# A change to a kernel

A Trainium2 kernel in raw Bass. Each change is traced through the code before it is run; then its result is given, and at the end why.

## The inputs

From the reference program:

~~~python
kernel_name = 'mk_vit_tower_cls_d1_tok_img512_r4_04ffef'
~~~

The reference program's inputs, by name, type and shape:

~~~text
x: float32 [64, 2, 104, 104]
cls_tok: float32 [1, 1, 128]
L0_tok_gamma: float32 [10, 104, 104]
L0_tok_beta: float32 [10, 104, 104]
L0_tok_W: float32 [128, 10, 8, 8]
L0_tok_b: float32 [128]
L0_attn_x_mark_enc: float32 [32, 128, 4]
L0_attn_x_dec: float32 [32, 64, 128]
L0_attn_x_mark_dec: float32 [32, 64, 4]
L0_attn_edge_index: int32 [2, 1024]
L0_attn_W1: float32 [1, 4]
L0_attn_b1: float32 [4]
L0_attn_W2: float32 [4, 4]
L0_attn_b2: float32 [4]
L0_attn_Wp: float32 [128, 640]
L0_attn_bp: float32 [128]
L0_ffn_ln_g: float32 [128]
L0_ffn_ln_b: float32 [128]
L0_ffn_Wq: float32 [128, 128]
L0_ffn_Wk: float32 [128, 128]
L0_ffn_Wv: float32 [128, 128]
L0_ffn_Wo: float32 [128, 128]
L0_ffn_qn_g: float32 [64]
L0_ffn_kn_g: float32 [64]
L0_ffn_gate_W: float32 [128, 8]
L0_ffn_gate_b: float32 [8]
L0_ffn_W1: float32 [8, 128, 512]
L0_ffn_b1: float32 [8, 512]
L0_ffn_W2: float32 [8, 512, 128]
L0_ffn_b2: float32 [8, 128]
~~~

## The kernel

This version passes the check below. Parts that the changes do not touch are left out, as marked.

~~~python
from contextlib import ExitStack
import concourse.bass as bass
from concourse import mybir
F32 = mybir.dt.float32
F16 = mybir.dt.float16
I32 = mybir.dt.int32
ALU = mybir.AluOpType
ACT = mybir.ActivationFunctionType
AX = mybir.AxisListType
B, C, S = 64, 2, 104
HP, PATCH = 4, 8
NP = S // PATCH
FRAME = S + 2 * HP
NG1 = FRAME // PATCH
SHIFTS = 5
D = 128
TOK = NP * NP + 1
NB = 4
G = B // NB
T = NB * TOK
TH = T // 2
QC = TOK // 2
TILES = T // QC
H, DH = 2, 64
E, FF = 8, 512
CH = FF // D
SLOTS = E * CH
GATE_PARTS = ((0, 1), (1, 4), (4, E))
LAG = 3
NHID, NPART = 3, 4
EPS_TOK, EPS_LN, EPS_L2 = 1e-7, 1e-5, 1e-12
EDGES = 1024
EK = EDGES // 128
STAGE = E * FF // 2
AREA = 23800
LN2_SLOTS = {"cast": 0, "hx": 1, "hx_lo": 2}
GATE_SLOTS = {"turn": 1, "turned": 0}
QK_SLOTS = {"q": 5, "k": 7, "sums": 9, "root0": 9, "root1": 9, "root2": 10, "wide": 12, "cast": 14, "kn": 13}
EARLY_SLOTS = {"fix0": 4, "fix1": 5, "fix2": 7, "fix3": 8, "tok_hi": 10, "mean": 16, "dev": 15, "sq": 17,
               "var": 19, "root0": 19, "root1": 19, "root2": 20, "cast": 23, "xn": 22, "xn_lo": 23, "edges": 27,
               "relu0": 27, "relu1": 28, "relu2": 29, "relu3": 30}
RSQRT_SEED = 0x5F3759DF
W_ROW = 8
MASKED = -1e30
COUNT = C * SHIFTS * S * S
KP = C * PATCH * PATCH
R1, R0 = 4, 4
COL_B1, COL_TB, COL_BP, COL_LNG, COL_LNB, COL_CLS, COL_QN, COL_KN = 0, 32, 33, 34, 35, 36, 37, 38
PACK_A = {"gamma": SHIFTS * NP * NP, "conv_w": SHIFTS * D}
PACK_B = {"beta": SHIFTS * NP * NP, "cols": 39, "scal": 28, "wp": 5 * D, "wv_t": D, "wo": D,
          "wqk": 2 * D, "gate_w": E, "gate_b": E, "b2": E}
def vit_tower(nc, cells1, cells0, pack_a, pack_b, edge, w1, w2, out):
    with ExitStack() as ctx:
        def sb(name, shape, dt=F32):
            return ctx.enter_context(nc.sbuf_tensor(name, shape, dt))
        def sem(name):
            return ctx.enter_context(nc.semaphore(name))
        bank = [ctx.enter_context(nc.psum_tensor(f"pair{i}", [128, 2, 512], F32)) for i in range(4)]
# ... lines 59 to 61 left out
        def flat(pair):
            return pair[:, :, :].rearrange("p b n -> p (b n)")
        def halves(ps):
            return ps[:, :, 0:TH]
        def two(ap):
            return ap.rearrange("p (b n) -> p b n", b=2)
        ht = sb("ht", [128, B * TOK])
        ws = sb("ws", [128, 4 * SLOTS * D // 2])
        w1h, w1l, w2h, w2l = (ws[:, i * SLOTS * D // 2:(i + 1) * SLOTS * D // 2].bitcast(F16) for i in range(4))
# ... lines 71 to 83 left out
        area = sb("area", [128, AREA])
# ... lines 85 to 110 left out
        ROOTS = {"qk": slice(0, 4 * TILES), "ln1": slice(4 * TILES, 5 * TILES), "ln2": slice(5 * TILES, 6 * TILES)}
# ... lines 112 to 121 left out
        gate_dram = nc.dram_tensor("gate_scratch", (E, T), F32, kind="Internal").ap()
        at = [0]
        def take(n, whole=area):
            at[0] += n
            return whole[:, at[0] - n:at[0]]
        N1, N0 = NG1 * B, NP * B
        row1 = [take(N1) for _ in range(R1)]
        row0 = [take(N0) for _ in range(R0)]
        sq1 = [take(N1) for _ in range(2)]
        sum_x, sum_sq, rim_x, rim_sq = (take(N1) for _ in range(4))
        xg = [[take(N0) for _ in range(SHIFTS)] for _ in range(2)]
        assert at[0] <= AREA
        at[0] = 0
        oh = take(2 * EK * D // 2, stage_all).bitcast(F16)
        iota_f, adj_n, adj = (take(D, stage_all) for _ in range(3))
        assert at[0] <= STAGE
        at[0] = 0
        dev, sq, h1 = take(T), take(T), take(4 * T)
        sqk, fix = h1[:, 0:T], h1[:, T:T + NB * NP * NP]
        xh, qs, kb, sqq = (take(T) for _ in range(4))
        xh_h, xh_l = take(T // 2).bitcast(F16), take(T // 2).bitcast(F16)
        w_at = at[0]
        hid = [take(T) for _ in range(NHID)]
        hh = [take(T // 2).bitcast(F16) for _ in range(NPART)]
        hl = [take(T // 2).bitcast(F16) for _ in range(NPART)]
        gbc = take(E * T)
        vp = gbc[0:QC, 0:NB * 512]
        probs = gbc[0:QC, NB * 512:NB * (512 + 6 * QC)]
        assert NB * (512 + 6 * QC) <= (E - 1) * T
        tmp = [take(T) for _ in range(2)]
        pt = [take(6 * QC) for _ in range(2)]
        k_wide = take(TILES * 128)[0:QC, :]
        y32, acc = take(T), take(T)
        yh, yl = take(T // 2).bitcast(F16), take(T // 2).bitcast(F16)
        assert at[0] <= AREA, at[0]
        staged = [stage_all[:, :], area[:, w_at:w_at + STAGE], area[:, w_at + STAGE:w_at + 3 * STAGE]]
        consts_ready, pack_a_in, pack_b_in, edge_in = map(sem, ("consts_ready", "pack_a_in", "pack_b_in", "edge_in"))
        row1_in = [sem(f"row1_in{k}") for k in range(R1)]
        row0_in = [sem(f"row0_in{k}") for k in range(R0)]
        xsum_done, xsq_done, sqsum_done = map(sem, ("xsum_done", "xsq_done", "sqsum_done"))
        fix_step, fixed = map(sem, ("fix_step", "fixed"))
        whi_done, wlo_done, oh_step = map(sem, ("whi_done", "wlo_done", "oh_step"))
        w_in = [sem(f"w_in{k}") for k in range(3)]
        pe_prep, act_prep, dve_prep, pool_prep = map(sem, ("pe_prep", "act_prep", "dve_prep", "pool_prep"))
        stat_step, act_stat, pe_stat, mul_done = map(sem, ("stat_step", "act_stat", "pe_stat", "mul_done"))
        conv_done, tok_done = map(sem, ("conv_done", "tok_done"))
        mean_ps, dev_ready, sq_ready, var_ps = map(sem, ("mean_ps", "dev_ready", "sq_ready", "var_ps"))
        var_out, root_ready, root_step, root_cast = (
            {kind: sem(f"{n}_{kind}") for kind in ROOTS}
            for n in ("var_out", "root_ready", "root_step", "root_cast"))
        tokh_ready, tokl_ready, xn_ready, xnh_ready, xnl_ready = map(
            sem, ("tokh_ready", "tokl_ready", "xn_ready", "xnh_ready", "xnl_ready"))
        g_ps, h1_ready, gcn_ps, h2_ready = map(sem, ("g_ps", "h1_ready", "gcn_ps", "h2_ready"))
        mean2_ps, dev2_ready, sq2_ready, var2_ps = map(sem, ("mean2_ps", "dev2_ready", "sq2_ready", "var2_ps"))
        hx_ready, hxh_ready, hxl_ready, split_step = map(sem, ("hx_ready", "hxh_ready", "hxl_ready", "split_step"))
        q_ps, q_ready, k_ps, k_ready = map(sem, ("q_ps", "q_ready", "k_ps", "k_ready"))
        ss_ready, ss_ps, wide_ready, kn_ready = map(sem, ("ss_ready", "ss_ps", "wide_ready", "kn_ready"))
        vp_ps, vp_ready, score_ps, max_ready = map(sem, ("vp_ps", "vp_ready", "score_ps", "max_ready"))
        nb_ready, exp_ready, rs_ready, p_ready = map(sem, ("nb_ready", "exp_ready", "rs_ready", "p_ready"))
        pt_ps, pt_ready, pv_ps, y_ready = map(sem, ("pt_ps", "pt_ready", "pv_ps", "y_ready"))
        yh_ready, yl_ready = map(sem, ("yh_ready", "yl_ready"))
        logit_ps, lg_step, lge_ready, gate_step = map(sem, ("logit_ps", "lg_step", "lge_ready", "gate_step"))
        gt_ps, gt_ready, gate_out = map(sem, ("gt_ps", "gt_ready", "gate_out"))
        gate_in = [sem(f"gate_in{n}") for n in range(len(GATE_PARTS))]
        hid_ps_ready, hid_ready, hhi_act, hhi_dve = map(sem, ("hid_ps_ready", "hid_ready", "hhi_act", "hhi_dve"))
        hlo_ready, chunk_used, tmp_ready, acc_step = map(sem, ("hlo_ready", "chunk_used", "tmp_ready", "acc_step"))
        half_used, half_ready, out_done = map(sem, ("half_used", "half_ready", "out_done"))
        PREP_PE, PREP_ACT, PREP_DVE = 8, 9, 22
        def col(n):
            return cols[:, n:n + 1]
        def tokens(g):
            return two(ht[:, bass.ds(g * T, T)])
        SCORE = H * 3 * QC
        def score_at(h, c):
            return h * 3 * QC + c * QC, (c + 1) * QC
        def score_ps_at(b):
            return hid_ps[b // 2][0:QC, :, (b % 2) * 3 * QC:(b % 2 + 1) * 3 * QC]
        def hi_on_act(slot):
            return slot % CH > 0
        def his(g, slot):
            return g * (SLOTS - E) + len([n for n in range(slot) if hi_on_act(n)])
        def steps_in(slots, slot):
            return [step for step, n in slots.items() if n == slot]
        def conv_ps(p):
            return (fr_ps, eo_ps)[p % 2]
        block = ctx.enter_context(nc.Block())
        @block.sync
        def _(sp):
            def load1(a):
                if a >= R1:
                    sp.wait_ge(mul_done, SHIFTS * (a - R1 + 1))
                    sp.wait_ge(xsum_done, a - R1 + 2)
                    sp.wait_ge(xsq_done, a - R1 + 2)
                sp.dma_start(row1[a % R1], cells1[a]).then_inc(row1_in[a % R1], 16)
            def load0(p):
                if p >= R0:
                    sp.wait_ge(mul_done, SHIFTS * (p - R0 + 1))
                sp.dma_start(row0[p % R0], cells0[p]).then_inc(row0_in[p % R0], 16)
            load0(0)
            load1(1)
            load1(0)
            for p in range(1, NP):
                load1(p + 1)
                load0(p)
                if p == 1:
                    sp.dma_start(packs["pack_b"][:, :], pack_b).then_inc(pack_b_in, 16)
                if p == W_ROW:
                    sp.wait_ge(pe_prep, PREP_PE)
                    sp.wait_ge(dve_prep, PREP_DVE)
                    sp.dma_start(staged[0], w1[:, 0:STAGE]).then_inc(w_in[0], 16)
            sp.wait_ge(stat_step, 8)
            sp.dma_start(staged[1], w1[:, STAGE:2 * STAGE]).then_inc(w_in[1], 16)
            def gates(g, later=True):
                sp.wait_ge(gt_ready, g + 1)
                sp.dma_start(gate_dram, gt_t[:, :]).then_inc(gate_out, 16)
                sp.wait_ge(gate_out, 16 * (g + 1))
                if later:
                    sp.wait_ge(tmp_ready, g * E)
                for n, (e0, e1) in enumerate(GATE_PARTS):
                    sp.dma_start(gbc[:, e0 * T:e1 * T], gate_dram[e0:e1, :].rearrange("e t -> (e t)")
                                 .partition_broadcast(128)).then_inc(gate_in[n], 16)
            def store(g):
                sp.wait_ge(acc_step, E * (g + 1))
                sp.dma_start(out[:, bass.ds(g * T, T)], acc).then_inc(out_done, 16)
            sp.wait_ge(conv_done, NP)
            sp.dma_start(staged[2], w2).then_inc(w_in[2], 16)
            gates(0, later=False)
            with sp.Fori(1, G - 1) as g:
                store(g - 1)
                gates(g)
            store(G - 2)
            gates(G - 1)
            store(G - 1)
            sp.wait_ge(out_done, 16 * G)
        @block.gpsimd
        def _(pool):
            pool.memset(ident[:, :], 0.0).then_inc(pool_prep, 1)
            pool.memset(mask[:, :], 0.0).then_inc(pool_prep, 1)
            pool.memset(head_m[:, :], 0.0).then_inc(pool_prep, 1)
            pool.iota(iota_f, [[1, D]], base=0, channel_multiplier=0,
                      allow_small_or_imprecise_dtypes=True).then_inc(pool_prep, 1)
            pool.memset(mean_m[:, :], 1.0 / D).then_inc(pool_prep, 1)
            pool.memset(count_m[:, :], 1.0 / COUNT).then_inc(pool_prep, 1)
            for n, v in enumerate((EPS_TOK, EPS_LN, EPS_LN * EPS_LN, EPS_L2)):
                pool.memset(eps[:, n:n + 1], v).then_inc(pool_prep, 1)
            pool.wait_ge(pool_prep, 10)
            for h in range(H):
                pool.memset(head_m[h * DH:(h + 1) * DH, h * DH:(h + 1) * DH], 1.0).then_inc(pool_prep, 1)
            pool.wait_ge(pool_prep, 12)
            pool.affine_select(out=ident[:, :], in_=ident[:, :], compare_op=ALU.not_equal, fill=1.0,
                               base=0, pattern=[[-1, 128]], channel_multiplier=1).then_inc(pool_prep, 1)
            pool.affine_select(out=mask[:, :], in_=mask[:, :], compare_op=ALU.is_ge, fill=MASKED,
                               base=0, pattern=[[-1, QC]], channel_multiplier=1).then_inc(pool_prep, 1)
            pool.memset(mean_16[:, :], 1.0 / D).then_inc(pool_prep, 1)
            pool.wait_ge(pool_prep, 15)
            pool.tensor_copy(ident16[:, :], ident[:, :]).then_inc(pool_prep, 1)
            pool.wait_ge(pool_prep, 16)
            pool.tensor_copy(identb[:, :], ident[0:QC, 0:QC]).then_inc(consts_ready, 1)
            for a in range(NG1):
                pool.wait_ge(row1_in[a % R1], 16 * (a // R1 + 1))
                if a == 0:
                    pool.tensor_copy(sum_x, row1[0]).then_inc(xsum_done, 1)
                    pool.tensor_copy(rim_x, row1[0]).then_inc(xsum_done, 1)
                else:
                    pool.wait_ge(xsum_done, a + 1)
                    pool.tensor_tensor(sum_x, sum_x, row1[a % R1], ALU.add).then_inc(xsum_done, 1)
            pool.tensor_tensor(rim_x, rim_x, row1[NP % R1], ALU.add).then_inc(xsum_done, 1)
            def tokens_lo(g):
                pool.wait_ge(tokh_ready, g + 1)
                pool.tensor_tensor(two(part_l), tokens(g), two(part_h), ALU.subtract).then_inc(tokl_ready, 1)
            tokens_lo(0)
            for i in range(2 * E):
                part, first = (i * FF // STAGE, i * FF % STAGE) if i < E else (2, (i - E) * FF)
                pool.wait_ge(w_in[part], 16)
                hi, lo = (w1h, w1l) if i < E else (w2h, w2l)
                w, src = slice((i % E) * FF, (i % E + 1) * FF), staged[part][:, first:first + FF]
                pool.tensor_copy(hi[:, w], src).then_inc(whi_done, 1)
                pool.wait_ge(whi_done, i + 1)
                pool.tensor_tensor(lo[:, w], src, hi[:, w], ALU.subtract).then_inc(wlo_done, 1)
            tokens_lo(1)
            def weigh(g, later=True, ahead=True):
                for e in range(E):
                    pool.wait_ge(tmp_ready, g * E + e + 1)
                    if e == 0:
                        if later:
                            pool.wait_ge(out_done, 16 * g)
                        pool.tensor_tensor(two(acc), two(tmp[0]), tokens(g), ALU.add).then_inc(acc_step, 1)
                    else:
                        pool.wait_ge(acc_step, g * E + e)
                        pool.tensor_tensor(acc, acc, tmp[e % 2], ALU.add).then_inc(acc_step, 1)
                        if e == 1 and ahead:
                            tokens_lo(g + 2)
            weigh(0, later=False)
            with pool.Fori(1, G - 2) as g:
                weigh(g)
            weigh(G - 2, ahead=False)
            weigh(G - 1, ahead=False)
        @block.scalar
        def _(act):
            act.dma_start(packs["pack_a"][:, :], pack_a).then_inc(pack_a_in, 16)
            act.dma_start(edge_i[:, :], edge).then_inc(edge_in, 16)
            def prep_evac(p):
                if p == 2:
                    act.wait_ge(pe_prep, 1)
                    nc.scalar.activation(conv_u[:, :], hid_ps[0][:, 0, 0:NP * NP], ACT.Copy).then_inc(act_prep, 1)
                    nc.scalar.activation(conv_b[:, :], hid_ps[0][:, 1, 0:NP * NP], ACT.Identity,
                                         bias=col(COL_TB)).then_inc(act_prep, 1)
                    act.wait_ge(dve_prep, 1)
                    nc.scalar.activation(deg[:, 1:2], deg[:, 0:1], ACT.Sqrt).then_inc(act_prep, 1)
                if p == 4:
                    act.wait_ge(pe_prep, 4)
                    nc.scalar.activation(adj, hid_ps[0][:, 0, 0:128], ACT.Copy).then_inc(act_prep, 1)
                if p == 5:
                    act.wait_ge(pe_prep, 6)
                    nc.scalar.activation(gcn_c[:, :], hid_ps[0][:, 0, 128:129], ACT.Identity,
                                         bias=col(COL_BP)).then_inc(act_prep, 1)
                    nc.scalar.activation(wvo[:, 0:D], hid_ps[0][:, 1, 0:D], ACT.Copy).then_inc(act_prep, 1)
                    nc.scalar.activation(wvo[:, D:2 * D], hid_ps[1][:, 1, 0:D], ACT.Copy).then_inc(act_prep, 1)
                if p == 6:
                    act.wait_ge(pe_prep, 8)
                    nc.scalar.activation(att_b[:, 0:3], hid_ps[0][:, 0, 256:259], ACT.Copy).then_inc(act_prep, 1)
                    act.wait_ge(dve_prep, PREP_DVE)
                    nc.scalar.activation(att_b[:, 3:4], hid_ps[0][:, 0, 256:257], ACT.Identity,
                                         scale=gq[:, 1:2]).then_inc(act_prep, 1)
            def squares(a):
                act.wait_ge(row1_in[a % R1], 16 * (a // R1 + 1))
                if a == 0:
                    nc.scalar.activation(sum_sq, row1[0], ACT.Square).then_inc(xsq_done, 1)
                    nc.scalar.activation(rim_sq, row1[0], ACT.Square).then_inc(xsq_done, 1)
                    return
                if a >= 3:
                    act.wait_ge(sqsum_done, a - 2)
                nc.scalar.activation(sq1[a % 2], row1[a % R1], ACT.Square).then_inc(xsq_done, 1)
            def tokens_out(p):
                act.wait_ge(conv_done, p + 1)
                dst = ht[:, :].rearrange("p (b t) -> p t b", t=TOK)[:, 1 + p * NP:1 + (p + 1) * NP, :]
                nc.scalar.activation(dst, flat(conv_ps(p))[:, 0:N0].rearrange("p (j b) -> p j b", b=B),
                                     ACT.Copy).then_inc(tok_done, 1)
# ... lines 360 to 366 left out
            act.wait_ge(pack_b_in, 16)
            nc.scalar.activation(ht[:, :].rearrange("p (b t) -> p t b", t=TOK)[:, 0, :],
                                 col(COL_CLS).broadcast_to([128, B]), ACT.Copy).then_inc(tok_done, 1)
            act.wait_ge(stat_step, 15)
            nc.scalar.activation(stat[:, 5 * B:6 * B], stat[:, 4 * B:5 * B], ACT.Sqrt, bias=eps[:, 0:1]).then_inc(act_stat, 1)
            def var_evac(g, kind, ready, n, scale, at):
                act.wait_ge(ready, g + 1)
                nc.scalar.activation(root_in[:, ROOTS[kind]], fr_ps[0:QC, 0, 0:n], ACT.Identity,
                                     bias=eps[0:QC, at:at + 1], scale=scale).then_inc(var_out[kind], 1)
            def early(g, step):
                if step == "tok_hi":
                    act.wait_ge(fixed, NB * (g + 1))
                    nc.scalar.activation(two(part_h), tokens(g), ACT.Copy).then_inc(tokh_ready, 1)
                if step == "sq":
                    act.wait_ge(dev_ready, g + 1)
# ... lines 382 to 384 left out
                if step[:4] == "relu":
                    c = int(step[4])
                    act.wait_ge(g_ps, g + 1)
                    nc.scalar.activation(two(h1[:, c * T:(c + 1) * T]), halves(fr_ps), ACT.Relu,
                                         bias=scal[:, 4 + c:5 + c], scale=scal[:, c:c + 1]).then_inc(h1_ready, 1)
            def graph(g, step):
                if step == "sq2":
                    act.wait_ge(dev2_ready, g + 1)
                    nc.scalar.activation(sq, dev, ACT.Square).then_inc(sq2_ready, 1)
                if step == "var2":
                    var_evac(g, "ln2", var2_ps, TILES, 1.0 + EPS_LN, 2)
            def queries_keys(g, step):
                if step == "q":
                    act.wait_ge(q_ps, g + 1)
                    nc.scalar.activation(two(sqq), halves(fr_ps), ACT.Square, bias=att_b[:, 0:1]).then_inc(ss_ready, 1)
                    nc.scalar.activation(two(qs), halves(fr_ps), ACT.Identity, bias=att_b[:, 3:4],
                                         scale=gq[:, 1:2]).then_inc(q_ready, 1)
                if step == "k":
                    act.wait_ge(k_ps, g + 1)
                    nc.scalar.activation(two(sqk), halves(fr_ps), ACT.Square, bias=att_b[:, 1:2]).then_inc(ss_ready, 1)
                    nc.scalar.activation(two(kb), halves(fr_ps), ACT.Identity, bias=att_b[:, 1:2]).then_inc(k_ready, 1)
                if step == "sums":
                    var_evac(g, "qk", ss_ps, 4 * TILES, 1.0, 3)
# ... lines 408 to 412 left out
            def values_evac(g, b, later):
                act.wait_ge(vp_ps, g * NB + b + 1)
                if b == 0 and later:
                    act.wait_ge(tmp_ready, g * E - 1)
                nc.scalar.activation(vp[:, b * 512:(b + 1) * 512], hid_ps[b // 2][0:QC, b % 2, :],
                                     ACT.Copy).then_inc(vp_ready, 1)
            def exps(g, b):
                act.wait_ge(nb_ready, g * (NB // 2) + b // 2 + 1)
                for c in range(2):
                    for h in range(H):
                        n = 4 * b + 2 * c + h
                        o0, w = score_at(h, c)
                        nc.scalar.activation(probs[:, b * SCORE + o0:b * SCORE + o0 + w],
                                             score_ps_at(b)[:, h, c * QC:c * QC + w], ACT.Exp,
                                             bias=nbias[:, n:n + 1], scale=rq[:, n:n + 1],
                                             accum_out=sm[:, n:n + 1]).then_inc(exp_ready, 1)
            def y_evac(g, j):
                act.wait_ge(pv_ps, NB * g + 2 * (j + 1))
                nc.scalar.activation(y32[:, j * TH:(j + 1) * TH], hid_ps[0][:, j, 0:TH], ACT.Identity,
                                     bias=att_b[:, 2:3]).then_inc(y_ready, 1)
            def attention(g, later, ahead):
                for b in range(NB):
                    values_evac(g, b, later)
                for b in range(NB):
                    exps(g, b)
                y_evac(g, 0)
                if ahead:
                    graph(g + 1, "sq2")
                y_evac(g, 1)
                if ahead:
                    graph(g + 1, "var2")
                act.wait_ge(lg_step, 3 * (g + 1))
                nc.scalar.activation(lge[:, :], lg[:, :], ACT.Exp).then_inc(lge_ready, 1)
            def experts(g, slot):
                n = g * SLOTS + slot
                act.wait_ge(hid_ps_ready, n + 1)
                if slot >= NHID:
                    act.wait_ge(hlo_ready, n - NHID + 1)
                nc.scalar.activation(two(hid[slot % NHID]), halves(hid_ps[slot % 2]), ACT.Gelu_apprx_tanh,
                                     bias=col(COL_B1 + slot)).then_inc(hid_ready, 1)
                if hi_on_act(slot):
                    if slot >= NPART:
                        act.wait_ge(chunk_used, n - NPART + 1)
                    nc.scalar.activation(two(hh[slot % NPART]), halves(hid_ps[slot % 2]), ACT.Gelu_apprx_tanh,
                                         bias=col(COL_B1 + slot)).then_inc(hhi_act, 1)
            def ffn(g, ahead):
                for slot in range(SLOTS):
                    experts(g, slot)
                    for step in steps_in(LN2_SLOTS, slot):
                        graph(g + 1, step)
                    for step in steps_in(QK_SLOTS, slot):
                        queries_keys(g + 1, step)
                    if ahead:
                        for step in steps_in(EARLY_SLOTS, slot):
                            early(g + 2, step)
# ... lines 468 to 477 left out
            attention(0, False, True)
            with act.Fori(1, G - 1) as g:
                ffn(g - 1, True)
                attention(g, True, True)
# ... lines 482 to 486 left out
        def _(pe):
# ... lines 488 to 527 left out
            def conv(p):
                if p >= 2:
                    pe.wait_ge(tok_done, p - 1)
                for s in range(SHIFTS):
                    pe.wait_ge(mul_done, SHIFTS * p + s + 1)
                    for a, b in ((0, 512), (512, N0)):
                        last = mm(flat(conv_ps(p))[:, a:b], conv_w[:, s * D:(s + 1) * D], xg[p % 2][s][:, a:b],
                                  start=(s == 0), stop=(s == SHIFTS - 1))
                last.then_inc(conv_done, 1)
# ... lines 537 to 542 left out
            def both(lhs, rhs, start=True, stop=True):
                for j in range(2):
                    last = mm(fr_ps[:, j, 0:TH], lhs, rhs[:, j, :], start=start, stop=stop)
                return last
            def of_xn(w_hi, w_lo, stop=True):
                both(w_hi, two(part_h), stop=False)
                both(w_hi, two(part_l), start=False, stop=False)
                return both(w_lo, two(part_h), start=False, stop=stop)
            def means(src):
                for t in range(TILES):
                    last = mm(fr_ps[0:QC, 0, t:t + 1], src[:, t * QC:(t + 1) * QC], mean_m[:, 0:1],
                              start=True, stop=True)
                return last
# ... lines 556 to 568 left out
            def early(g, step, later=True):
                if step == "mean":
# ... lines 571 to 573 left out
                    both(mean_16[:, :], two(part_h), stop=False)
                    both(mean_16[:, :], two(part_l), start=False).then_inc(mean_ps, 1)
                if step == "var":
                    pe.wait_ge(sq_ready, g + 1)
# ... lines 578 to 583 left out
            def graph(g, step):
# ... lines 585 to 592 left out
                if step == "mean2":
                    pe.wait_ge(h2_ready, g + 1)
                    both(mean_m[:, :], tokens(g)).then_inc(mean2_ps, 1)
                if step == "var2":
                    pe.wait_ge(sq2_ready, g + 1)
# ... lines 598 to 600 left out
            def of_hx(c):
                both(wqk_h[:, c:c + D], two(xh_h), stop=False)
                both(wqk_h[:, c:c + D], two(xh_l), start=False, stop=False)
                return both(wqk_l[:, c:c + D], two(xh_h), start=False)
# ... lines 605 to 622 left out
            def values(g, b, later):
                if b == 0 and later:
                    pe.wait_ge(hhi_act, his(g, 0) - 1)
                if b == 2 and later:
                    pe.wait_ge(hhi_act, his(g, 0))
                for k in range(2):
                    t = 2 * b + k
                    for n, (x_part, w_part) in enumerate(((xh_h, wvo_h), (xh_l, wvo_h), (xh_h, wvo_l))):
                        last = mm(hid_ps[b // 2][0:QC, b % 2, k * H * D:(k + 1) * H * D],
                                  x_part[:, t * QC:(t + 1) * QC], w_part[:, :], start=(n == 0), stop=(n == 2))
                last.then_inc(vp_ps, 1)
# ... lines 634 to 650 left out
            def turn_probs(g, b, later):
                pe.wait_ge(p_ready, g * NB + b + 1)
                if b >= 2:
                    pe.wait_ge(pt_ready, g * NB + b - 1)
                elif later:
                    pe.wait_ge(tmp_ready, g * E)
                for n in range(3 * H):
                    last = tr(eo_ps[0:QC, b % 2, n * QC:(n + 1) * QC],
                              probs[:, b * SCORE + n * QC:b * SCORE + (n + 1) * QC], ident[0:QC, 0:QC])
                last.then_inc(pt_ps, 1)
            def weigh(g, b):
                pe.wait_ge(pt_ready, g * NB + b + 1)
                for k in range(2):
                    for h in range(H):
                        v0 = b * 512 + k * H * D + h * D
                        p0 = h * 3 * QC + k * TOK
                        y0 = (b % 2) * TOK
                        last = mm(hid_ps[0][:, b // 2, y0 + k * QC:y0 + TOK], vp[:, v0:v0 + D],
                                  pt[b % 2][0:QC, p0:p0 + TOK - k * QC],
                                  start=(k == 0 and h == 0), stop=(k == 1 and h == H - 1))
                last.then_inc(pv_ps, 1)
            def gates(g, step):
                if step == "turn":
                    pe.wait_ge(gate_step, 3 * (g + 1))
                    for t in range(TILES):
                        b, m = t // NB, t % NB
                        last = tr(eo_ps[0:E, b, m * QC:(m + 1) * QC], gts[:, t * E:(t + 1) * E], ident[0:QC, 0:QC])
                    last.then_inc(gt_ps, 1)
            def attention(g, later, ahead):
                def graph_of(*steps):
                    if ahead:
                        for step in steps:
                            graph(g + 1, step)
# ... lines 684 to 720 left out
            def experts_out(g, m):
                n = g * SLOTS + m
                pe.wait_ge(hlo_ready, n + 1)
                if m == 0:
                    pe.wait_ge(gt_ready, g + 1)
                if m and m % CH == 0:
                    pe.wait_ge(half_ready, g * E + m // CH)
                w = slice(m * D, (m + 1) * D)
                for j in range(2):
                    if j and m and m % CH == 0:
                        pe.wait_ge(tmp_ready, g * E + m // CH)
                    for i, (lhs, rhs) in enumerate(((w2h, hh[m % NPART]), (w2h, hl[m % NPART]), (w2l, hh[m % NPART]))):
                        last = mm(eo_ps[:, j, 0:TH], lhs[:, w], rhs[:, j * TH:(j + 1) * TH],
                                  start=(m % CH == 0 and i == 0), stop=(m % CH == CH - 1 and i == 2))
                    if j == 0 and m % CH == CH - 1:
                        last.then_inc(half_used, 1)
                last.then_inc(chunk_used, 1)
            def ffn(g, ahead):
                for slot in range(SLOTS + LAG):
                    if slot < SLOTS:
                        experts_in(g, slot)
                        for step in steps_in(LN2_SLOTS, slot):
                            graph(g + 1, step)
                        for step in steps_in(GATE_SLOTS, slot):
                            gates(g, step)
                        for step in steps_in(QK_SLOTS, slot):
                            queries_keys(g + 1, step)
                        if ahead:
                            for step in steps_in(EARLY_SLOTS, slot):
                                early(g + 2, step)
                    else:
                        values(g + 1, slot - SLOTS, True)
                    if slot >= LAG:
                        experts_out(g, slot - LAG)
# ... lines 755 to 779 left out
        def _(dve):
            v = nc.vector
            def prepare(p):
# ... lines 783 to 790 left out
                if p == 2:
                    dve.wait_ge(pe_prep, 2)
                    v.tensor_reduce(deg[:, 0:1], hid_ps[1][:, 0, 0:D], AX.X, ALU.add).then_inc(dve_prep, 1)
                    dve.wait_ge(act_prep, 3)
                    v.reciprocal(deg[:, 2:3], deg[:, 1:2]).then_inc(dve_prep, 1)
# ... lines 796 to 800 left out
                if p == 5:
                    dve.wait_ge(pe_prep, 5)
                    for k in range(4):
                        src = hid_ps[1][:, 0, k * D:(k + 1) * D]
                        for c in range(4):
# ... lines 806 to 808 left out
                            else:
                                dve.wait_ge(dve_prep, 4 + 4 * (k - 1) + c + 1)
                                v.scalar_tensor_tensor(dst, src, w, dst, ALU.mult, ALU.add).then_inc(dve_prep, 1)
                    dve.wait_ge(act_prep, 7)
                    for n, (src, hi, lo) in enumerate((
# ... lines 814 to 823 left out
            def square_sum(a):
                dve.wait_ge(xsq_done, a + 2)
                if a >= 2:
                    dve.wait_ge(sqsum_done, a - 1)
                v.tensor_tensor(sum_sq, sum_sq, sq1[a % 2], ALU.add).then_inc(sqsum_done, 1)
                if a == NP:
                    v.tensor_tensor(rim_sq, rim_sq, sq1[a % 2], ALU.add).then_inc(sqsum_done, 1)
            for p in range(NP):
                dve.wait_ge(row0_in[p % R0], 16 * (p // R0 + 1))
# ... lines 833 to 851 left out
            for n, (whole, rim) in enumerate(((sum_x, rim_x), (sum_sq, rim_sq))):
                for a, full, side in ((whole, sums, side_sums), (rim, rims, side_rims)):
                    v.tensor_reduce(full[:, n * B:(n + 1) * B], a.rearrange("p (c b) -> p b c", b=B),
                                    AX.X, ALU.add).then_inc(stat_step, 1)
                    v.tensor_tensor(side[:, n * B:(n + 1) * B], a[:, 0:B], a[:, N1 - B:N1], ALU.add).then_inc(stat_step, 1)
            dve.wait_ge(stat_step, 8)
            v.scalar_tensor_tensor(rims, rims, -2.0, side_rims, ALU.mult, ALU.add).then_inc(stat_step, 1)
            dve.wait_ge(stat_step, 9)
            v.scalar_tensor_tensor(side_sums, side_sums, -2.0, rims, ALU.mult, ALU.add).then_inc(stat_step, 1)
            dve.wait_ge(stat_step, 10)
            v.scalar_tensor_tensor(stat[:, 0:2 * B], sums, 5.0, side_sums, ALU.mult, ALU.add).then_inc(stat_step, 1)
            dve.wait_ge(pe_stat, 1)
            v.tensor_copy(stat[:, 2 * B:3 * B], hid_ps[0][:, 0, 0:B]).then_inc(stat_step, 1)
# ... lines 865 to 878 left out
            def roots(g, kind, n):
                x, y, t = (buf[:, ROOTS[kind]] for buf in (root_in, root, root_t))
                if n == 0:
                    dve.wait_ge(var_out[kind], g + 1)
                    v.tensor_scalar(y.bitcast(I32), x.bitcast(I32), -0.5, float(RSQRT_SEED),
                                    ALU.mult, ALU.add).then_inc(root_step[kind], 1)
                dve.wait_ge(root_step[kind], 9 * g + 3 * n + 1)
                v.scalar_tensor_tensor(t, y, -0.5, y, ALU.mult, ALU.mult).then_inc(root_step[kind], 1)
                dve.wait_ge(root_step[kind], 9 * g + 3 * n + 2)
                v.tensor_tensor(t, t, x, ALU.mult).then_inc(root_step[kind], 1)
                dve.wait_ge(root_step[kind], 9 * g + 3 * n + 3)
                v.scalar_tensor_tensor(y, t, 1.5, y, ALU.add, ALU.mult).then_inc(
                    root_step[kind] if n < 2 else root_ready[kind], 1)
            def early(g, step):
                if step[:3] == "fix":
                    b = int(step[3])
                    fix_b, h_b = fix[:, b * NP * NP:(b + 1) * NP * NP], ht[:, bass.ds(g * T + (b * TOK + 1), NP * NP)]
                    v.scalar_tensor_tensor(fix_b, conv_u[:, :], img[:, bass.ds(g * NB + (B + b), 1)], conv_b[:, :],
                                           ALU.mult, ALU.add).then_inc(fix_step, 1)
                    dve.wait_ge(fix_step, NB * g + (b + 1))
                    v.scalar_tensor_tensor(h_b, h_b, img[:, bass.ds(g * NB + b, 1)], fix_b,
                                           ALU.mult, ALU.add).then_inc(fixed, 1)
                if step == "dev":
                    dve.wait_ge(mean_ps, g + 1)
                    v.tensor_tensor(two(dev), tokens(g), halves(fr_ps), ALU.subtract).then_inc(dev_ready, 1)
                if step[:4] == "root":
                    roots(g, "ln1", int(step[4]))
                if step == "xn":
                    dve.wait_ge(root_cast["ln1"], g + 1)
                    v.tensor_tensor(two(dev), two(dev), halves(fr_ps), ALU.mult).then_inc(xn_ready, 1)
                    dve.wait_ge(xn_ready, g + 1)
                    v.tensor_copy(part_h, dev).then_inc(xnh_ready, 1)
# ... lines 911 to 913 left out
            def graph(g, step):
                if step == "h2":
                    dve.wait_ge(gcn_ps, g + 1)
                    v.scalar_tensor_tensor(tokens(g), halves(fr_ps), gcn_c[:, 0:1], tokens(g),
                                           ALU.add, ALU.add).then_inc(h2_ready, 1)
                if step == "dev2":
                    dve.wait_ge(mean2_ps, g + 1)
                    dve.wait_ge(h2_ready, g + 1)
                    v.tensor_tensor(two(dev), tokens(g), halves(fr_ps), ALU.subtract).then_inc(dev2_ready, 1)
                if step == "roots2":
                    for n in range(3):
                        roots(g, "ln2", n)
                if step == "hx":
                    dve.wait_ge(root_cast["ln2"], g + 1)
                    v.scalar_tensor_tensor(two(xh), two(dev), col(COL_LNG), halves(fr_ps),
                                           ALU.mult, ALU.mult).then_inc(hx_ready, 1)
                    dve.wait_ge(hx_ready, g + 1)
# ... lines 931 to 934 left out
            def queries_keys(g, step):
                if step[:4] == "root":
                    roots(g, "qk", int(step[4]))
                if step == "kn":
                    dve.wait_ge(root_cast["qk"], g + 1)
                    v.tensor_tensor(two(kb), two(kb), halves(fr_ps), ALU.mult).then_inc(kn_ready, 1)
            def maxima(g, m):
                dve.wait_ge(score_ps, g * (NB // 2) + m + 1)
                mx4 = mx[:, 8 * m:8 * m + 8].rearrange("p (i c h) -> p c i h", c=2, h=H)
                ps = hid_ps[m][0:QC, :, 0:2 * 3 * QC].rearrange("p h (i n) -> p i h n", i=2)
                for c in range(2):
                    v.tensor_reduce(mx4[:, c], ps[:, :, :, c * QC:(2 * c + 1) * QC],
                                    AX.X, ALU.max).then_inc(max_ready, 1)
                dve.wait_ge(max_ready, 2 * (g * (NB // 2) + m + 1))
                v.scalar_tensor_tensor(nbias[:, 8 * m:8 * m + 8], mx[:, 8 * m:8 * m + 8], -1.0,
                                       rq[:, 8 * m:8 * m + 8], ALU.mult, ALU.mult).then_inc(nb_ready, 1)
            def normalise(g, b):
                dve.wait_ge(exp_ready, 4 * (g * NB + b + 1))
                v.reciprocal(rs[:, 4 * b:4 * b + 4], sm[:, 4 * b:4 * b + 4]).then_inc(rs_ready, 1)
                dve.wait_ge(rs_ready, g * NB + b + 1)
                for c in range(2):
                    for h in range(H):
                        o0, w = score_at(h, c)
                        p = probs[:, b * SCORE + o0:b * SCORE + o0 + w]
                        n = 4 * b + 2 * c + h
                        last = v.tensor_scalar(p, p, rs[:, n:n + 1], None, ALU.mult)
                last.then_inc(p_ready, 1)
            def turned(g, b):
                dve.wait_ge(pt_ps, g * NB + b + 1)
                if b >= 2:
                    dve.wait_ge(pv_ps, g * NB + b - 1)
                v.tensor_copy(pt[b % 2][0:QC, :], eo_ps[0:QC, b % 2, 0:SCORE]).then_inc(pt_ready, 1)
            def y_parts(g, j):
                half = slice(j * TH, (j + 1) * TH)
                dve.wait_ge(y_ready, 2 * g + j + 1)
                v.tensor_copy(yh[:, half], y32[:, half]).then_inc(yh_ready, 1)
                dve.wait_ge(yh_ready, 2 * g + j + 1)
                v.tensor_tensor(yl[:, half], y32[:, half], yh[:, half], ALU.subtract).then_inc(yl_ready, 1)
            def attention(g, later, ahead):
                maxima(g, 0)
                maxima(g, 1)
# ... lines 976 to 980 left out
                normalise(g, 3)
                if ahead:
                    graph(g + 1, "h2")
                turned(g, 2)
                turned(g, 3)
                y_parts(g, 0)
                if ahead:
                    graph(g + 1, "dev2")
                y_parts(g, 1)
                dve.wait_ge(logit_ps, g + 1)
                lg3 = lg[:, :].rearrange("p (t e) -> p t e", e=E)
                v.tensor_tensor(lg3, eo_ps[0:QC, 0, 0:TILES * E].rearrange("p (t e) -> p t e", e=E),
                                gate_bs.unsqueeze(1).broadcast_to([QC, TILES, E]), ALU.add).then_inc(lg_step, 1)
                dve.wait_ge(lg_step, 3 * g + 1)
                v.tensor_reduce(gm[:, 0:TILES], lg3, AX.X, ALU.max).then_inc(lg_step, 1)
                dve.wait_ge(lg_step, 3 * g + 2)
                v.tensor_tensor(lg3, lg3, gm[:, 0:TILES].unsqueeze(2).broadcast_to([QC, TILES, E]),
                                ALU.subtract).then_inc(lg_step, 1)
                if ahead:
                    roots(g + 1, "ln2", 0)
                dve.wait_ge(lge_ready, g + 1)
                lge3 = lge[:, :].rearrange("p (t e) -> p t e", e=E)
                v.tensor_reduce(gm[:, TILES:2 * TILES], lge3, AX.X, ALU.add).then_inc(gate_step, 1)
                dve.wait_ge(gate_step, 3 * g + 1)
                v.reciprocal(gm[:, 0:TILES], gm[:, TILES:2 * TILES]).then_inc(gate_step, 1)
                dve.wait_ge(gate_step, 3 * g + 2)
                v.tensor_tensor(gts[:, :].rearrange("p (t e) -> p t e", e=E), lge3,
                                gm[:, 0:TILES].unsqueeze(2).broadcast_to([QC, TILES, E]),
                                ALU.mult).then_inc(gate_step, 1)
                if ahead:
                    roots(g + 1, "ln2", 1)
                    roots(g + 1, "ln2", 2)
            def gates(g, step, later):
                if step == "turned":
                    dve.wait_ge(gt_ps, g + 1)
                    if later:
                        dve.wait_ge(gate_out, 16 * g)
                    v.tensor_copy(two(gt_t[:, :]), halves(eo_ps)[0:E]).then_inc(gt_ready, 1)
            def experts(g, slot):
                n = g * SLOTS + slot
                dve.wait_ge(hid_ready, n + 1)
                if slot >= NPART:
                    dve.wait_ge(chunk_used, n - NPART + 1)
                if hi_on_act(slot):
                    dve.wait_ge(hhi_act, his(g, slot + 1))
                else:
                    v.tensor_copy(hh[slot % NPART], hid[slot % NHID]).then_inc(hhi_dve, 1)
                    dve.wait_ge(hhi_dve, g * E + slot // CH + 1)
                v.tensor_tensor(hl[slot % NPART], hid[slot % NHID], hh[slot % NPART], ALU.subtract).then_inc(hlo_ready, 1)
            def weigh(g, e):
                dve.wait_ge(half_used, g * E + e + 1)
                part = [n for n, (e0, e1) in enumerate(GATE_PARTS) if e0 <= e < e1][0]
                dve.wait_ge(gate_in[part], 16 * (g + 1))
                if e >= 2:
                    dve.wait_ge(acc_step, g * E + e - 1)
                for j, done in enumerate((half_ready, tmp_ready)):
                    if j:
                        dve.wait_ge(chunk_used, g * SLOTS + (e + 1) * CH)
                    v.scalar_tensor_tensor(tmp[e % 2][:, j * TH:(j + 1) * TH], eo_ps[:, j, 0:TH], b2_s[:, e:e + 1],
                                           gbc[:, e * T + j * TH:e * T + (j + 1) * TH], ALU.add, ALU.mult).then_inc(done, 1)
            def expert_slot(g, slot):
                if slot >= LAG and (slot - LAG) % CH == CH - 1:
                    weigh(g, (slot - LAG) // CH)
                if slot < SLOTS:
                    experts(g, slot)
            def ffn(g, successor=True, ahead=True, later=True):
                for slot in range(SLOTS + LAG):
                    expert_slot(g, slot)
                    for step in steps_in(GATE_SLOTS, slot):
                        gates(g, step, later)
                    if successor:
                        for step in steps_in(LN2_SLOTS, slot):
                            graph(g + 1, step)
                        for step in steps_in(QK_SLOTS, slot):
                            queries_keys(g + 1, step)
                    if ahead:
                        for step in steps_in(EARLY_SLOTS, slot):
                            early(g + 2, step)
            for step in EARLY_SLOTS:
                early(0, step)
            for step in ("h2", "dev2", "roots2", "hx", "hx_lo"):
                graph(0, step)
            for slot in range(SLOTS):
                for step in steps_in(QK_SLOTS, slot):
                    queries_keys(0, step)
                for step in steps_in(EARLY_SLOTS, slot):
                    early(1, step)
            attention(0, False, True)
            ffn(0, later=False)
            attention(1, True, True)
            with dve.Fori(2, G - 1) as g:
                ffn(g - 1)
                attention(g, True, True)
            ffn(G - 2, ahead=False)
            attention(G - 1, True, False)
            ffn(G - 1, successor=False, ahead=False)
def kernel(**inputs):
    import numpy as np
    import concourse.bacc as bacc
    from concourse.bass_utils import run_bass_kernel_spmd
    def a(name):
        return np.asarray(inputs[name])
    def pack(layout, parts):
        for name, n in layout.items():
            assert parts[name].shape == (128, n), name
        return np.ascontiguousarray(np.concatenate([parts[name] for name in layout], axis=1))
# ... lines 1087 to 1090 left out
    def patches(v):
        return v.reshape(SHIFTS, C, NP, PATCH, NP, PATCH).transpose(1, 3, 5, 0, 2, 4).reshape(KP, -1)
    vectors = [a("L0_ffn_b1").reshape(-1, D), a("L0_tok_b"), a("L0_attn_bp"), a("L0_ffn_ln_g"), a("L0_ffn_ln_b"),
               a("cls_tok").reshape(1, D), np.tile(a("L0_ffn_qn_g"), H), np.tile(a("L0_ffn_kn_g"), H)]
# ... lines 1095 to 1098 left out
    pack_b = pack(PACK_B, {
        "beta": patches(a("L0_tok_beta")),
        "cols": np.concatenate([v.reshape(-1, D) for v in vectors]).T,
        "scal": np.tile(np.concatenate(scalars), (128, 1)),
        "wp": a("L0_attn_Wp").reshape(D, D, 5).transpose(1, 2, 0).reshape(D, -1),
        "wv_t": a("L0_ffn_Wv").T, "wo": a("L0_ffn_Wo"), "wqk": np.concatenate([a("L0_ffn_Wq"), a("L0_ffn_Wk")], axis=1),
        "gate_w": a("L0_ffn_gate_W"), "gate_b": np.tile(a("L0_ffn_gate_b"), (128, 1)),
# ... lines 1106 to 1112 left out
    args = [nc.dram_tensor(n, v.shape, mybir.dt.from_np(v.dtype), kind="ExternalInput").ap() for n, v in arrays.items()]
    args.append(nc.dram_tensor("tower_out", (D, B * TOK), F32, kind="ExternalOutput").ap())
# ... lines 1115 to 1118 left out
~~~

## The check

Each version is built for the chip and then run in the instruction-level simulator with its race detector on. The run must end, and the outputs must be finite and agree with the reference within bounds. A version can fail by a data race, a semaphore race, a deadlock, NaN or inf, wrong values, a read of memory that it has not written, or a refusal by the build. The simulator fills memory that was never written with NaN and refuses most reads of bytes that still belong to an earlier tile. The race detector takes semaphore waits and drains, with what follows from them, as order. Queue order serves between TensorE's matmuls and transposes, except in the row-tile case below; on another engine it does not order a compute instruction's write after an earlier compute instruction's read, whatever the distance. It also counts as data races, when nothing orders them, two engines on one PSUM bank and 32-partition quadrant, reads included; two matmuls from different row tiles of one tiling mode into one bank and quadrant; and two Pool instructions in which different Q7 cores both read or both write the same 16 partitions, the cores being counted from each operand's start partition. A wait on an engine's compute instruction covers its earlier compute instructions. Most reads of SBUF or PSUM bytes last written under another tensor's name are refused, padding included.

## Change 1, to the kernel above

~~~diff
--- before.py
+++ after.py
@@ -151,7 +151,7 @@
         tmp = [take(T) for _ in range(2)]
         pt = [take(6 * QC) for _ in range(2)]
         k_wide = take(TILES * 128)[0:QC, :]
-        y32, acc = take(T), take(T)
+        y32 = take(T)
         yh, yl = take(T // 2).bitcast(F16), take(T // 2).bitcast(F16)
         assert at[0] <= AREA, at[0]
         staged = [stage_all[:, :], area[:, w_at:w_at + STAGE], area[:, w_at + STAGE:w_at + 3 * STAGE]]
@@ -184,8 +184,8 @@
         gt_ps, gt_ready, gate_out = map(sem, ("gt_ps", "gt_ready", "gate_out"))
         gate_in = [sem(f"gate_in{n}") for n in range(len(GATE_PARTS))]
         hid_ps_ready, hid_ready, hhi_act, hhi_dve = map(sem, ("hid_ps_ready", "hid_ready", "hhi_act", "hhi_dve"))
-        hlo_ready, chunk_used, tmp_ready, acc_step = map(sem, ("hlo_ready", "chunk_used", "tmp_ready", "acc_step"))
-        half_used, half_ready, out_done = map(sem, ("half_used", "half_ready", "out_done"))
+        hlo_ready, chunk_used, tmp_ready = map(sem, ("hlo_ready", "chunk_used", "tmp_ready"))
+        half_used, half_ready, base_done, out_done = map(sem, ("half_used", "half_ready", "base_done", "out_done"))
         PREP_PE, PREP_ACT, PREP_DVE = 8, 9, 22
         def col(n):
             return cols[:, n:n + 1]
@@ -240,19 +240,20 @@
                 for n, (e0, e1) in enumerate(GATE_PARTS):
                     sp.dma_start(gbc[:, e0 * T:e1 * T], gate_dram[e0:e1, :].rearrange("e t -> (e t)")
                                  .partition_broadcast(128)).then_inc(gate_in[n], 16)
-            def store(g):
-                sp.wait_ge(acc_step, E * (g + 1))
-                sp.dma_start(out[:, bass.ds(g * T, T)], acc).then_inc(out_done, 16)
+            def base(g):
+                sp.wait_ge(h2_ready, g + 1)
+                sp.dma_start(out[:, bass.ds(g * T, T)], ht[:, bass.ds(g * T, T)]).then_inc(base_done, 16)
             sp.wait_ge(conv_done, NP)
             sp.dma_start(staged[2], w2).then_inc(w_in[2], 16)
+            base(0)
             gates(0, later=False)
             with sp.Fori(1, G - 1) as g:
-                store(g - 1)
+                base(g)
                 gates(g)
-            store(G - 2)
+            base(G - 1)
             gates(G - 1)
-            store(G - 1)
-            sp.wait_ge(out_done, 16 * G)
+            sp.wait_ge(base_done, 16 * G)
+            sp.wait_ge(out_done, 16 * E * G)
         @block.gpsimd
         def _(pool):
             pool.memset(ident[:, :], 0.0).then_inc(pool_prep, 1)
@@ -303,14 +304,12 @@
                 for e in range(E):
                     pool.wait_ge(tmp_ready, g * E + e + 1)
                     if e == 0:
-                        if later:
-                            pool.wait_ge(out_done, 16 * g)
-                        pool.tensor_tensor(two(acc), two(tmp[0]), tokens(g), ALU.add).then_inc(acc_step, 1)
-                    else:
-                        pool.wait_ge(acc_step, g * E + e)
-                        pool.tensor_tensor(acc, acc, tmp[e % 2], ALU.add).then_inc(acc_step, 1)
-                        if e == 1 and ahead:
-                            tokens_lo(g + 2)
+                        pool.wait_ge(base_done, 16 * (g + 1))
+                    if e or later:
+                        pool.wait_ge(out_done, 16 * (g * E + e))
+                    pool.dma_start(out[:, bass.ds(g * T, T)], tmp[e % 2], accum_op=ALU.add).then_inc(out_done, 16)
+                    if e == 1 and ahead:
+                        tokens_lo(g + 2)
             weigh(0, later=False)
             with pool.Fori(1, G - 2) as g:
                 weigh(g)
@@ -1032,7 +1031,7 @@
                 part = [n for n, (e0, e1) in enumerate(GATE_PARTS) if e0 <= e < e1][0]
                 dve.wait_ge(gate_in[part], 16 * (g + 1))
                 if e >= 2:
-                    dve.wait_ge(acc_step, g * E + e - 1)
+                    dve.wait_ge(out_done, 16 * (g * E + e - 1))
                 for j, done in enumerate((half_ready, tmp_ready)):
                     if j:
                         dve.wait_ge(chunk_used, g * SLOTS + (e + 1) * CH)
~~~

### Trace

1. The diff, in order.
 - Layout: `acc` leaves `area`; `yh` and `yl` move down by T = 680 words.
 - Semaphores: `acc_step` goes and `base_done` comes. `out_done` now counts 16 per expert.
 - SP: `store(g)` becomes `base(g)`, a DMA from `ht` to `out` after `h2_ready`. The order is base(0), gates(0), base(1), gates(1) and so on. The end waits for `16 * G` and `16 * E * G`.
 - Pool: the adds into `acc` become accumulating DMAs from `tmp[e % 2]` to `out`.
 - DVE: `weigh` for e >= 2 waits on `out_done` in place of `acc_step`.

2. Space and legality. The take total shrinks, so `assert at[0] <= AREA` still holds. The accumulating DMA is issued from Pool, and the Trainium skill's DMA page ties accumulation during DMA to the GpSimd path. Source and destination are both F32 [128, 680], so there is no cast. The destination names each element once.

3. Does `base(g)` read finished tokens? `v.scalar_tensor_tensor(tokens(g), ...).then_inc(h2_ready, 1)` is the last printed write of that slice, and the fixes and `tokens_out` come before it. `sp.wait_ge(h2_ready, g + 1)` covers it. Later groups write other slices.

4. Can SP deadlock? base(1) needs `h2_ready` 2, which DVE gives in attention(0). gates(0) before it needs `gt_ready` 1, from ffn(0) slot 0, which is later than attention(0). With B = 64 and NB = 4, G = 16. The loop runs g = 1..14, then base(15) and gates(15). There are sixteen bases, and no printed wait points backwards.

5. The accumulation chain on `out`. At g=0, e=0 Pool waits `base_done` 16. At e=1 it waits `out_done` 16, at e=7 it waits 112, and at g=1, e=0 it waits 128. At g=15, e=7 it waits 16*127, and the final wait is 16*128. Each accumulating DMA is issued only when the previous one has landed, so every `out_done` value names one set of increments.

6. `base_done` gets no such chain. base(0) posts 16 and base(1) posts 16 to the same semaphore. Between them SP runs gates(0), which waits for `gt_ready` 1 and `gate_out` 16. Neither wait is on base(0)'s own semaphore: `gate_out` belongs to another DMA, and `gt_ready` comes from DVE through `gt_ps`. Nothing printed before base(1) waits on `base_done`; its first reader is Pool in weigh(0), and SP reads it only at the end.

7. Can base(1) be in flight when Pool waits for 16? Pool reaches the wait after `tmp_ready` 1, at DVE slot LAG + CH - 1 = 6 of ffn(0). base(1) can issue once gates(0) has issued its three broadcasts, following `gt_ready` 1 from slot 0. Its `h2_ready` 2 is already present. Moreover, the first `weigh` needs `gate_in[0]`, issued just before base(1). So base(1) is unordered with Pool's wait.

8. What that means. The Trainium skill's DMA page says two DMAs in flight on one semaphore can fill each other's count, and that completion is not FIFO per issuing engine. `pool.wait_ge(base_done, 16 * (g + 1))` at g=0 can therefore be met by some of base(0)'s increments plus some of base(1)'s, if nothing that Pool waited for earlier shows base(0) landed. Being on the same SP queue does not by itself repair this. If it passes early, the accumulate into `out[:, 0:680]` also meets base(0)'s unfinished write.

9. A middle trip. base(8) is issued after gates(7), whose `sp.wait_ge(tmp_ready, g * E)` asks for 56 and shows that group 6 has been weighed. DVE's weigh(6, 7) waited for `out_done`, hence for Pool's `base_done` wait of group 6, so base(6) has been waited for. base(7) has not: its wait belongs to weigh(7). Adjacent pairs overlap in every group, the last pair 14 and 15 included.

10. Reuse of `tmp` inside a group. DVE at e=2 waits `out_done` 16*(8g + 1), which is DMA e=0 of the group, the reader of `tmp[0]`. At e=7 it waits 16*(8g + 6), covering DMA e=5. The index is right for e >= 2.

11. Reuse across groups. At g=1, e=0 there is no `out_done` wait, and `tmp[0]` was last read by DMA e=6 of group 0. Formerly `store(g - 1)` held SP on `acc_step` 8 before gates(1), and DVE's `gate_in` wait passed that on. That wait left with `store`. gates(1) now has `tmp_ready` 8, which shows only that DVE wrote e=7, after `out_done` reached 96, or DMAs 0 to 5.

12. Does another path close it? Pool's `tokens_lo(2)` precedes DMA e=6, and `tokens_lo(3)` follows DMA e=1 of group 1. PE's `half_used` comes from matmuls on `hh` and `hl`. No printed line reaches DVE from DMA 6 or 7 of group 0. The write of `tmp[0]` at weigh(1, 0) is thus unordered with DMA 6's read, and `tmp[1]` at weigh(1, 1) with DMA 7's. This is a data race one group later than step 8.

13. `gate_dram` and `gbc`. DVE's weigh(0, 7) waited for `gate_in[2]` before it raised `gt_ready` to 2, so the rewrite of `gate_dram` follows the broadcast reads. The `gbc` rewrite follows `tmp_ready` 8. Both survive the loss of `store`. PE and DVE bodies left out in part (`early`, `graph`, `experts_in`) are not needed for these findings.

14. Weighing. Two faults stand on printed lines. The first met is in group 0: Pool's `base_done` wait of 16 while base(0) and base(1) may both be posting to it. The second is the `tmp` overwrite at the start of group 1, a data race that would be met if the first were let through. The forecast is a semaphore race on `base_done`, with a data race as the nearest alternative.

Verdict before the run: it fails with a semaphore race (chance of passing: 4 in 100).

### Result

The version failed with a data race.

~~~text
RaceCondition: Single-core race (core 0)
WRITE(area) without proper synchronization with prior op READ(area) that updates out_done to 112, but this WRITE only waited on out_done >= 96. The prior op is SDMA packets on SWDGE queue 0 (qPoolDynamic) engines 0,1,2,3,4,5,6,7,8,9,10,11,12,13,14,15 (#6 on engine 0).
Prior Instruction I-333 :  PL DMACopy wait:S[out_done]>=96 out=[dt.float32@tower_out_set:[[10880, 128], [1, 680]]] in=[dt.float32@area_set+17680:[[23800, 128], [1, 680]]] queue=qPoolDynamic mode=Copy oob_is_err=True cce_op=AluOpType.add single_packet=False ant_dge_precooked=False  update:S[out_done]+=16
Current Instruction I-4709 : DVE TensorScalarPtr wait:S[gate_in0]>=R[DVE_tmp_4706] out=[dt.float32@area_set+17680:[[23800, 128], [1, 340]]] in=[dt.float32@pair2_set:[[1024, 128], [1, 340]], dt.float32@pack_b_sb_set+2080:[[2088, 128], [1, 1]], dt.float32@area_set+12240:[[23800, 128], [1, 340]]] op0=AluOpType.add reverse0=False op1=AluOpType.mult reverse1=False apply_transpose=False is_tensor_scalar_addr=False is_scalar_tensor_tensor=True is_tensor_tensor_scan=False negate_second_output=False  update:S[half_ready]++1
~~~

## Trying a fix

Steps 11 and 12: I-333 is expert 6 of group 0 reading `tmp[0]` (112 = 16*7), I-4709 is group 1's first `weigh` write, covered only to 96. From the second group on, experts 0 and 1 need the wait. Step 6's unchained `base_done` is mended too.

~~~diff
--- before.py
+++ after.py
@@ -244,4 +244,5 @@
                 sp.wait_ge(h2_ready, g + 1)
                 sp.dma_start(out[:, bass.ds(g * T, T)], ht[:, bass.ds(g * T, T)]).then_inc(base_done, 16)
+                sp.wait_ge(base_done, 16 * (g + 1))
             sp.wait_ge(conv_done, NP)
             sp.dma_start(staged[2], w2).then_inc(w_in[2], 16)
@@ -1027,9 +1028,9 @@
                     dve.wait_ge(hhi_dve, g * E + slot // CH + 1)
                 v.tensor_tensor(hl[slot % NPART], hid[slot % NHID], hh[slot % NPART], ALU.subtract).then_inc(hlo_ready, 1)
-            def weigh(g, e):
+            def weigh(g, e, later):
                 dve.wait_ge(half_used, g * E + e + 1)
                 part = [n for n, (e0, e1) in enumerate(GATE_PARTS) if e0 <= e < e1][0]
                 dve.wait_ge(gate_in[part], 16 * (g + 1))
-                if e >= 2:
+                if later or e >= 2:
                     dve.wait_ge(out_done, 16 * (g * E + e - 1))
                 for j, done in enumerate((half_ready, tmp_ready)):
@@ -1038,12 +1039,12 @@
                     v.scalar_tensor_tensor(tmp[e % 2][:, j * TH:(j + 1) * TH], eo_ps[:, j, 0:TH], b2_s[:, e:e + 1],
                                            gbc[:, e * T + j * TH:e * T + (j + 1) * TH], ALU.add, ALU.mult).then_inc(done, 1)
-            def expert_slot(g, slot):
+            def expert_slot(g, slot, later=True):
                 if slot >= LAG and (slot - LAG) % CH == CH - 1:
-                    weigh(g, (slot - LAG) // CH)
+                    weigh(g, (slot - LAG) // CH, later)
                 if slot < SLOTS:
                     experts(g, slot)
             def ffn(g, successor=True, ahead=True, later=True):
                 for slot in range(SLOTS + LAG):
-                    expert_slot(g, slot)
+                    expert_slot(g, slot, later)
                     for step in steps_in(GATE_SLOTS, slot):
                         gates(g, step, later)
~~~

At g=1 the waits become 112 for e=0 and 128 for e=1, which cover the last readers of `tmp[0]` and `tmp[1]`; group 0 keeps its old waits. Each base DMA lands before SP issues the next, so `base_done` counts are distinct. Neither wait points forwards, and no space is added. The remaining risk is a fault on left-out lines that leaned on `acc_step` order. Chance of passing: 88 in 100.

The patched version passed the check.

The run confirms that the two guarded waits and the chained `base_done` together pass; the patched version was not run on a chip. The patch cures the `tmp` race. No run tested the `base_done` hunk alone, so its need is not proven. It gives up the overlap of a base DMA with SP's following `gates(g)`. Waiting for `16 * g` before the base DMA from group 1 on would chain them too and keep that overlap.

## Why change 1 failed

In the passing kernel `store(g - 1)` held SP on `acc_step` before `gates(g)`, and DVE's `gate_in` wait passed Pool's reads of both `tmp` buffers on. A write that reuses a buffer has to be ordered after the DMA's read of it, and here only a wait that covers that DMA's completion would give the order. That rests on the code and the message; the Trainium skill's DMA page adds that the full completion count is the order an author has.

A chip has no other order either, so it could send overwritten data. Attention(1) lies between the two accesses, so an actual hit may be rare (not run).

The trace in hindsight. Steps 11 and 12 reached the reported race exactly, with the right 96 and the lost `store` wait. Step 14 went wrong: "The first met is in group 0". It ranked the `base_done` overlap first by program time and took for granted that the checker would report it.

The run got past Pool's group 0 wait, since I-333 follows it, and no semaphore race was reported there; the message does not say why. Base(1) had been issued by then too, because I-4709 waits on a broadcast of gates(1), which SP issues after base(1). So the mixed count that step 8 forecast was not borne out by the run. For wrong counting on a chip, base(0) must still be unfinished when base(1) posts, yet `gates(0)` first waits `gt_ready` 1, which comes after all of attention(0). The `tmp` reuse lacks order on every schedule.

The patched version also removes the `base_done` suspicion: `sp.wait_ge(base_done, 16 * (g + 1))` after each base DMA holds the next one back until the counted increments have come.

To carry over. When a change replaces a consumer whose wait also protected buffer reuse through another engine, check the first reuses after a group boundary, where an `e >= 2` guard skips. Rank an access pair with no ordering path above a semaphore overlap until the waits that lead up to the counting wait have been traced too.
